# A change to a kernel

A Trainium2 kernel in raw Bass. Each change is traced through the code before it is run; then its result is given, and at the end why.

## The inputs

From the reference program:

~~~python
kernel_name = 'mk_xattn_ffn_d2_seqx_r8_b9f777'
~~~

The reference program's inputs, by name, type and shape:

~~~text
x: float32 [4, 256, 128]
ctx_1024: float32 [4, 256, 128]
L0_xattn_w_cq: float32 [128]
L0_xattn_b_cq: float32 []
L0_xattn_w_c: float32 [128]
L0_xattn_b_c: float32 []
L0_xattn_w_q: float32 [128]
L0_xattn_b_q: float32 []
L0_xattn_W_l: float32 [128, 512]
L0_xattn_b_l: float32 [128]
L0_ffn_Wg: float32 [128, 8]
L0_ffn_W1: float32 [8, 128, 256]
L0_ffn_W2: float32 [8, 128, 256]
L0_ffn_W3: float32 [8, 256, 128]
L1_xattn_W_q: float32 [128, 128]
L1_xattn_W_k: float32 [128, 128]
L1_xattn_W_v: float32 [128, 128]
L1_xattn_W_o: float32 [128, 128]
L1_xattn_b_o: float32 [128]
L1_ffn_kernel: bfloat16 [128, 128]
L1_ffn_input_scale: float32 [1]
L1_ffn_kernel_scale: float32 [1]
L1_ffn_bias: bfloat16 [128]
~~~

## The kernel

This version passes the check below. Parts that the changes do not touch are left out, as marked.

~~~python
import concourse.bass as bass
from concourse import mybir
from contextlib import ExitStack
P = 128
BATCH, SEQ = 4, 256
TOK = BATCH * SEQ
NT = TOK // P
TPB = SEQ // P
HALF = TOK // 2
TPH = NT // 2
E, HID = 8, 256
HB = HID // P
HALVES = ((0, TPH), (TPH, NT))
CHUNKS = ((0, TPH), (TPH, NT - TPB), (NT - TPB, NT))
UNITS = 2 * E
HEADS, HD = 16, 8
HPG = 4
G = HEADS // HPG
QUAD = 32
SHIFT_ROW = 24
WARM_UP = 8
EPS = 1e-5
ATT_SCALE = HD ** -0.5
C_AQ, C_AK, C_ONE, C_IOTA, C_ID = 0, 1, 2, 3, 3 + E
C_ZERO = C_IOTA
N_CONST = C_ID + P
S_WCQ, S_WQ, S_WC, S_B, S_SIN, S_SK, N_SMALL = 0, 1, 2, 3, 6, 7, 8
def build(nc, x_d, ctx_d, ctxT_d, small_d, const_d, wl_d, bl_d, wg_d, w12_d, w3_d,
          wq_d, wk_d, wv_d, wo_d, bo_d, fk_d, fb_d, rw_d, out_d):
    fp32, r32 = mybir.dt.float32, mybir.dt.float32r
    bf16, fp16 = mybir.dt.bfloat16, mybir.dt.float16
    i32, u32 = mybir.dt.int32, mybir.dt.uint32
    ALU = mybir.AluOpType
    ACT = mybir.ActivationFunctionType
    AX = mybir.AxisListType
    stack = ExitStack()
    with stack:
        def sb(name, shape, dt=fp32):
            return stack.enter_context(nc.sbuf_tensor(name, shape, dt))
        def sem(name):
            return stack.enter_context(nc.semaphore(name))
        def plain(ap):
            return ap.bitcast(fp32)
        const = sb("const", [P, N_CONST])
        small = sb("small", [P, N_SMALL])
        ident = const[:, C_ID:C_ID + P]
        ident16 = sb("ident16", [P, P], bf16)
        expo = sb("expo", [P, NT])
        wl = sb("wl", [P, 4, P])
        bl = sb("bl", [P, P])
# ... lines 51 to 54 left out
        w3raw = raw[:, E * 2 * HID:].rearrange("p (e c) -> p e c", e=E)
        WX = 2 * HID + HB * P
        wx = sb("wx", [P, E, 2, WX], r32)
        w12, w3 = wx[:, :, :, 0:2 * HID], wx[:, :, :, 2 * HID:WX]
        wxs = sb("wxs", [P, 2, 2, WX], r32)
        wqkraw = sb("wqkraw", [P, 2, G * P])
        wqk = sb("wqk", [P, 2, 2, G * P], r32)
# ... lines 62 to 67 left out
        xs = sb("xs", [P, NT, P])
        xn = sb("xn", [P, NT, P])
        xT = sb("xT", [P, 2, TOK], r32)
        ctx = sb("ctx", [P, NT, P])
        ctxT = sb("ctxT", [P, TOK])
        ctxTs = sb("ctxTs", [P, 2, TOK], r32)
        stats = sb("stats", [P, NT, 6])
        mv = sb("mv", [P, NT, 2])
        vpe = sb("vpe", [P, NT])
        rstd = sb("rstd", [P, NT])
        cT = sb("cT", [P, TOK])
        cpT = sb("cpT", [P, TOK])
        att = sb("att", [P, NT, SEQ])
        attT = sb("attT", [P, BATCH, TPB, SEQ])
        c2qT = cpT
        ccT = sb("ccT", [P, TOK])
        nmax = sb("nmax", [P, NT])
        rsum = sb("rsum", [P, NT])
        rinv = sb("rinv", [P, NT])
        bsum = sb("bsum", [P, 2])
        cv = sb("cv", [P, NT])
        bnmax = sb("bnmax", [1, BATCH])
        brow = ccT[0:1, :]
        bden = sb("bden", [1, 2 * BATCH])
        bcol = sb("bcol", [P, NT])
        q2c = sb("q2c", [P, BATCH])
        w14 = sb("w14", [P, BATCH, P])
        logit = sb("logit", [P, NT, E])
# ... lines 96 to 101 left out
        rwT = sb("rwT", [E, TOK])
        logitT = rwT
        rwb = sb("rwb", [P, 2, TOK])
        accT = cpT
        yw = ccT[:, :].rearrange("p (u t) -> p u t", u=2)
        att_flat = att[:, :, :].rearrange("p t q -> p (t q)")
        tanhs = att_flat[:, 0:TOK].rearrange("p (k t) -> p k t", k=HB)
# ... lines 109 to 117 left out
        N_PROBS = HPG * TPB * SEQ
# ... lines 119 to 128 left out
        nmr = sb("nmr", [P, NT])
# ... lines 130 to 137 left out
        kq = sb("kq", [P, P], bf16)
        kovf = sb("kovf", [P, P], fp16)
        kv, ke, kr = (bl[:, :], rwb[:, 0, 0:P], rwb[:, 0, P:2 * P])
        res = cT[:, :].rearrange("p (t d) -> p t d", t=NT)
        lone = {i: stack.enter_context(nc.psum_tensor(f"bank{i}", [P, 512], fp32)) for i in (0, 1, 2, 7)}
        pair = [stack.enter_context(nc.psum_tensor(f"banks{i}{i + 1}", [P, 1024], fp32)) for i in (3, 5)]
        bk = [lone[i] if i in lone else pair[(i - 3) // 2][:, 512 * ((i - 3) % 2):512 * ((i - 3) % 2 + 1)]
              for i in range(8)]
        names = """
          ld_x0 ld_x1 ld_ctx ld_const ld_small ld_bl ld_wl ld_wg ld_w12 ld_w3 ld_att stored setup ident16_s v_zero km_zero w12_hi w12_lo w3_hi w3_lo ctx_hi
          ctx_lo wqk_hi wqk_lo wg_hi wg_lo v_ps v_ev bl_added st1 ag1 ve1 rs1 ln1 st2 ag2 ve2 rs2 ln2 st3 ag3
          ve3 rs3 ln3 st4 ag4 ve4 rs4 ln4 ln4_act cT_ps cT_ev cpT_ev cw_ps s_ps s_max s_exp s_rinv s_norm aT_ps
          aT_ev c2q_ps c2q_ev cc_ev bsum_s cv_s row_ps row_max row_exp row_inv bcol_ps bcol_ev q2c_ps q2c_ev
          w14_s z_ps z_add xT_ps xT_hi xT_lo logitT_ps logitT_ev logit_ps logit_ev top_s topi_s gap_s gap_exp
          route_s w12_in0 w12_in1 w3_in0 w3_in1 rwT_ps rwT_ev rw_out rwb0 rwb1 uv_ps tanh_s gate_s hid_s hid_hi
          hid_lo y_ps y_w y_acc accT_ps moe_s x3T_ps x3T_hi x3T_lo early_ps proj_ps q_hi k_hi qs_s ks_s km_act
# ... lines 154 to 156 left out
        S = {n: sem(n) for n in names}
# ... lines 158 to 210 left out
        def _(pool):
# ... lines 212 to 217 left out
            def inverse_deviation(n, part, span):
                tiles = slice(*span)
                pool.wait_ge(S[f"ag{n}"], span[1])
                pool.tensor_scalar(vpe[:, tiles], mv[:, tiles, 1], EPS, None, ALU.add).then_inc(S[f"ve{n}"], 1)
                pool.wait_ge(S[f"ve{n}"], part + 1)
                pool.tensor_tensor(rstd[:, tiles], vpe[:, tiles], expo[:, tiles], ALU.pow).then_inc(S[f"rs{n}"], 1)
                pool.wait_ge(S[f"rs{n}"], part + 1)
            pool.wait_ge(S["setup"], 1)
            for h in range(2):
                inverse_deviation(1, h, HALVES[h])
            def w12_lo(*experts):
                for e in experts:
                    pool.wait_ge(S["w12_hi"], e + 1)
                    pool.tensor_tensor(w12[:, e, 1, :], w12raw[:, e, :], plain(w12[:, e, 0, :]), ALU.subtract)\
                        .then_inc(S["w12_lo"], 1)
            w12_lo(0, 1, 2, 3, 4, 5, 6, 7)
            for h in range(2):
                inverse_deviation(2, h, HALVES[h])
            pool.wait_ge(S["ln2"], NT)
            for e in range(0, E, 2):
                pool.wait_ge(S["w3_hi"], e // 2 + 1)
                pool.tensor_tensor(w3[:, e:e + 2, 1, :], w3raw[:, e:e + 2, :], plain(w3[:, e:e + 2, 0, :]),
                                   ALU.subtract).then_inc(S["w3_lo"], 1)
# ... lines 241 to 323 left out
        def _(act):
            act.dma_start(const[:, :], const_d).then_inc(S["ld_const"], 16)
            act.dma_start(small[:, :], small_d).then_inc(S["ld_small"], 16)
            act.dma_start(bl[:, :], bl_d).then_inc(S["ld_bl"], 16)
            act.dma_start(wg[:, :], wg_d).then_inc(S["ld_wg"], 16)
            act.wait_ge(S["ld_const"], 16)
            act.copy(ident16[:, :], ident).then_inc(S["ident16_s"], 1)
            for dst, src in ((wqkraw[:, 0, :], wq_d), (wqkraw[:, 1, :], wk_d), (wv[:, :], wv_d),
# ... lines 332 to 334 left out
            for h in range(2):
                cols = slice(h * HALF, (h + 1) * HALF)
                act.wait_ge(S["cT_ps"], h + 1)
                act.activation(cpT[:, cols], bk[h][:, :], ACT.Identity, scale=small[:, S_WCQ:S_WCQ + 1],
                               bias=small[:, S_WQ:S_WQ + 1]).then_inc(S["cpT_ev"], 1)
                act.copy(cT[:, cols], bk[h][:, :]).then_inc(S["cT_ev"], 1)
            def w12_hi(*experts):
                act.wait_ge(S["ld_w12"], 16)
                for e in experts:
                    act.copy(w12[:, e, 0, :], w12raw[:, e, :]).then_inc(S["w12_hi"], 1)
            def row_exp(b):
                act.wait_ge(S["row_max"], b // 2 + 1)
                c0 = (b % 2) * SEQ
                act.activation(brow[:, b * SEQ:(b + 1) * SEQ], bk[b // 2][0:1, c0:c0 + SEQ], ACT.Exp,
                               bias=bnmax[:, b:b + 1], accum_out=bden[:, b:b + 1]).then_inc(S["row_exp"], 1)
            def turned(b):
                act.wait_ge(S["aT_ps"], b + 1)
                act.copy(attT[:, b, :, :], bk[2 + b][:, :]).then_inc(S["aT_ev"], 1)
            for t in range(NT):
                act.wait_ge(S["s_max"], t // TPB + 1)
                c0 = (t % TPB) * SEQ
                act.activation(att[:, t, :], bk[2 + t // TPB][:, c0:c0 + SEQ], ACT.Exp,
                               bias=nmax[:, t:t + 1], accum_out=rsum[:, t:t + 1]).then_inc(S["s_exp"], 1)
            act.wait_ge(S["ld_wg"], 16)
            act.copy(wgs[:, 0, :], wg[:, :]).then_inc(S["wg_hi"], 1)
            w12_hi(0, 1)
            turned(0)
            turned(1)
            for b in range(BATCH):
                row_exp(b)
            act.wait_ge(S["ld_att"], 7 * 16)
            act.wait_ge(S["rs_s"], 2)
            act.wait_ge(S["bl_added"], 1)
            act.activation(kv, fk[:, :], ACT.Copy, scale=rs[:, 1:2]).then_inc(S["kv_s"], 1)
            turned(2)
            turned(3)
            def query_context(h):
                act.wait_ge(S["c2q_ps"], h + 1)
                act.copy(c2qT[:, h * HALF:(h + 1) * HALF], bk[h][:, :]).then_inc(S["c2q_ev"], 1)
            query_context(0)
            act.wait_ge(S["bcol_ps"], 1)
            act.copy(bcol[:, :], bk[7][:, 16:16 + NT]).then_inc(S["bcol_ev"], 1)
            w12_hi(2)
            query_context(1)
            act.wait_ge(S["q_s"], 1)
            act.activation(kovf[:, :], kr, ACT.Copy, scale=144.0).then_inc(S["kovf_s"], 1)
            w12_hi(3, 4)
            act.wait_ge(S["q2c_ps"], 1)
            act.copy(q2c[:, :], bk[7][:, 32:32 + BATCH]).then_inc(S["q2c_ev"], 1)
            w12_hi(5, 6, 7)
            act.wait_ge(S["ld_w3"], 16)
            for e in range(0, E, 2):
                act.copy(w3[:, e:e + 2, 0, :], w3raw[:, e:e + 2, :]).then_inc(S["w3_hi"], 1)
            act.copy(wqk[:, 0, :, :], wqkraw[:, :, :]).then_inc(S["wqk_hi"], 1)
            for h in range(2):
                act.wait_ge(S["v_ps"], h + 1)
                act.copy(vall[:, h * TPH:(h + 1) * TPH, :], bk[6 + h][:, :]).then_inc(S["v_ev"], 1)
            act.copy(ctxTs[:, 0, :], ctxT[:, :]).then_inc(S["ctx_hi"], 1)
            for h in range(2):
                act.wait_ge(S["xT_ps"], h + 1)
                act.copy(xT[:, 0, h * HALF:(h + 1) * HALF], bk[4 + h][:, :]).then_inc(S["xT_hi"], 1)
            def gates(n, first):
                for k in range(HB):
                    act.wait_ge(S["uv_ps"], HB * n + k + 1)
                    if not first:
                        act.wait_ge(S["gate_s"], HB * (n - 1) + k + 1)
                    act.activation(tanhs[:, k, :], bk[2 * k][:, :], ACT.Tanh, scale=0.5).then_inc(S["tanh_s"], 1)
# ... lines 402 to 427 left out
            def norm_hi(h):
                act.wait_ge(S["x3T_ps"], h + 1)
                act.copy(xT[:, 0, h * HALF:(h + 1) * HALF], bk[3 + h][:, :]).then_inc(S["x3T_hi"], 1)
            def queries_hi(m):
                if not (isinstance(m, int) and m == 0):
                    act.wait_ge(S["qs_s"], m)
                act.copy(hiQ.bitcast(r32), bk[0][:, 0:SEQ]).then_inc(S["q_hi"], 1)
# ... lines 435 to 439 left out
            def proj_hi(m):
                act.wait_ge(S["proj_ps"], m + 1)
                queries_hi(m)
                keys_hi(m)
# ... lines 444 to 457 left out
            def o_copy(m, g, bank=7):
                act.wait_ge(S["pv_ps"], m + 1)
                act.copy(os_[:, g, :], bk[bank][:, SEQ:2 * SEQ]).then_inc(S["o_ev"], 1)
# ... lines 461 to 542 left out
        def _(dve):
            def moments(n, span, ready):
                if n > 1 and span[0] == 0:
                    dve.wait_ge(S[f"ln{n - 1}"], NT)
                for t in range(*span):
                    ready(t)
                    dve.bn_stats(stats[:, t, :], xs[:, t, :]).then_inc(S[f"st{n}"], 1)
                for t in range(*span):
                    dve.wait_ge(S[f"st{n}"], t + 1)
                    dve.bn_aggr(mv[:, t, :], stats[:, t, :]).then_inc(S[f"ag{n}"], 1)
            def scaled(n, part, span, out=xn):
                dve.wait_ge(S[f"ag{n}"], span[1])
                dve.wait_ge(S[f"rs{n}"], part + 1)
                for t in range(*span):
                    dve.tensor_scalar(out[:, t, :], xs[:, t, :], mv[:, t, 0:1], rstd[:, t:t + 1],
                                      ALU.subtract, ALU.mult).then_inc(S[f"ln{n}"], 1)
            def norm(n, ready):
                for h in range(2):
                    moments(n, HALVES[h], ready)
                for h in range(2):
                    scaled(n, h, HALVES[h])
            norm(1, lambda t: dve.wait_ge(S[f"ld_x{t // TPH}"], 16))
            dve.wait_ge(S["ln1"], NT)
            dve.wait_ge(S["ld_bl"], 16)
            dve.tensor_tensor(xs[:, :, :], xs[:, :, :], bl[:, :].unsqueeze(1).broadcast_to([P, NT, P]),
                              ALU.add).then_inc(S["bl_added"], 1)
            dve.wait_ge(S["ld_small"], 16)
            dve.tensor_tensor(bsum[:, 0:1], small[:, S_B:S_B + 1], small[:, S_B + 1:S_B + 2], ALU.add)\
                .then_inc(S["bsum_s"], 1)
# ... lines 572 to 574 left out
            dve.reciprocal(rs[:, 0:2], small[:, S_SIN:S_SIN + 2]).then_inc(S["rs_s"], 1)
            dve.tensor_tensor(rs[:, 2:3], small[:, S_SIN:S_SIN + 1], small[:, S_SK:S_SK + 1], ALU.mult)\
                .then_inc(S["rs_s"], 1)
            def normed(b):
                for t in range(TPB * b, TPB * (b + 1)):
                    dve.wait_ge(S["s_exp"], t + 1)
                    dve.reciprocal(rinv[:, t:t + 1], rsum[:, t:t + 1]).then_inc(S["s_rinv"], 1)
                    dve.wait_ge(S["s_rinv"], t + 1)
                    dve.tensor_scalar(att[:, t, :], att[:, t, :], rinv[:, t:t + 1], None, ALU.mult)\
                        .then_inc(S["s_norm"], 1)
            for b in range(BATCH):
                dve.wait_ge(S["s_ps"], b + 1)
                dve.tensor_reduce(nmax[:, TPB * b:TPB * (b + 1)], bk[2 + b][:, :].rearrange("p (t q) -> p t q", t=TPB),
                                  AX.X, ALU.max, negate=True).then_inc(S["s_max"], 1)
                if b > 0:
                    normed(b - 1)
            dve.wait_ge(S["cw_ps"], 1)
            dve.wait_ge(S["s_max"], BATCH)
            dve.wait_ge(S["bsum_s"], 2)
            dve.scalar_tensor_tensor(cv[:, :], bk[7][:, 0:NT], bsum[:, 1:2], nmax[:, :], ALU.add, ALU.subtract)\
                .then_inc(S["cv_s"], 1)
            normed(BATCH - 1)
            for h in range(2):
                dve.wait_ge(S["row_ps"], h + 1)
                dve.tensor_reduce(bnmax[:, 2 * h:2 * h + 2], bk[h][0:1, :].rearrange("p (b c) -> p b c", b=2),
                                  AX.X, ALU.max, negate=True).then_inc(S["row_max"], 1)
            dve.wait_ge(S["row_exp"], BATCH)
            dve.reciprocal(bden[:, BATCH:2 * BATCH], bden[:, 0:BATCH]).then_inc(S["row_inv"], 1)
            dve.wait_ge(S["wg_hi"], 1)
            dve.tensor_tensor(wgs[:, 1, :], wg[:, :], plain(wgs[:, 0, :]), ALU.subtract).then_inc(S["wg_lo"], 1)
            def power_of_two(v, e, scaled_s, count, base):
                dve.wait_ge(S[scaled_s], count)
                dve.tensor_scalar(e.bitcast(i32), v.bitcast(i32), 0x7F800000, None, ALU.bitwise_and)\
                    .then_inc(S["f_s"], 1)
                dve.wait_ge(S["f_s"], base + 1)
                dve.tensor_scalar(e, e, 2.0 ** -6, 1.5 * 2.0 ** 20, ALU.max, ALU.mult).then_inc(S["f_s"], 1)
                dve.wait_ge(S["f_s"], base + 2)
            def round_to_power(v, e, q, base):
                dve.tensor_tensor(q, v, e, ALU.add).then_inc(S["r_s"], 1)
                dve.wait_ge(S["r_s"], base + 1)
                dve.tensor_tensor(q, q, e, ALU.subtract).then_inc(S["q_s"], 1)
            def overflowed(dst, q, ovf, q_s, q_count, ovf_s, count):
                dve.wait_ge(S[q_s], q_count)
                dve.wait_ge(S[ovf_s], count)
                dve.scalar_tensor_tensor(dst, ovf, 0.0, q, ALU.mult, ALU.add).then_inc(S["xq_s"], 1)
            power_of_two(kv, ke, "kv_s", 1, 0)
            round_to_power(kv, ke, kr, 0)
            overflowed(kq[:, :], kr, kovf[:, :], "q_s", 1, "kovf_s", 1)
            for h in range(2):
                cols = slice(h * HALF, (h + 1) * HALF)
                dve.wait_ge(S["c2q_ev"], h + 1)
                dve.tensor_tensor(ccT[:, cols], c2qT[:, cols], cT[:, cols], ALU.mult).then_inc(S["cc_ev"], 1)
                if h == 0:
                    dve.wait_ge(S["q2c_ev"], 1)
                    dve.wait_ge(S["ld_wl"], 16)
                    for b in range(BATCH):
                        dve.scalar_tensor_tensor(w14[:, b, :], wl[:, 3, :], q2c[:, b:b + 1], wl[:, 0, :], ALU.mult,
                                                 ALU.add).then_inc(S["w14_s"], 1)
            dve.wait_ge(S["bl_added"], 1)
            for h in range(2):
                dve.wait_ge(S["z_ps"], h + 1)
                dve.tensor_tensor(xs[:, h * TPH:(h + 1) * TPH, :], xs[:, h * TPH:(h + 1) * TPH, :],
                                  bk[4 + h][:, :].rearrange("p (t d) -> p t d", t=TPH), ALU.add)\
                    .then_inc(S["z_add"], 1)
                moments(2, HALVES[h], lambda t: dve.wait_ge(S["z_add"], h + 1))
            for h in range(2):
                scaled(2, h, HALVES[h])
            for h in range(2):
                cols = slice(h * HALF, (h + 1) * HALF)
                dve.wait_ge(S["xT_hi"], h + 1)
# ... lines 645 to 715 left out
            def sum_moments(h):
                moments(3, HALVES[h], lambda t: dve.wait_ge(S["moe_s"], h + 1))
# ... lines 718 to 826 left out
            def chunk_power(c):
                cols = slice(CHUNKS[c][0] * P, CHUNKS[c][1] * P)
                power_of_two(fv[:, cols], fe[:, cols], "fv_s", c + 1, 2 * (c + 1))
            def chunk_rounded(c):
                cols = slice(CHUNKS[c][0] * P, CHUNKS[c][1] * P)
                round_to_power(fv[:, cols], fe[:, cols], fq[:, cols], c)
            def chunk_overflowed(c):
                cols = slice(CHUNKS[c][0] * P, CHUNKS[c][1] * P)
                q_s, q_count = ("q_pool", 1) if c == 0 else ("q_s", c + 1)
                overflowed(xq[:, cols], fq[:, cols], fovf[:, cols], q_s, q_count, "ovf_s", c + 1)
# ... lines 837 to 855 left out
        def _(pe):
            def three(out, w, x, start, stop):
                pe.matmul(out, w[0], x[0], start=start, stop=False)
                pe.matmul(out, w[0], x[1], start=False, stop=False)
                return pe.matmul(out, w[1], x[0], start=False, stop=stop)
            def turn(ln, out, bank, h):
                for t in range(TPH):
                    pe.wait_ge(S[ln], h * TPH + t + 1)
                    ins = pe.transpose(bk[bank][:, t * P:(t + 1) * P], xn[:, h * TPH + t, :], ident)
                ins.then_inc(S[out], 1)
            pe.wait_ge(S["setup"], 1)
            for _ in range(WARM_UP):
                pe.matmul(bk[7][:, 0:SEQ], negm[:, 0, 0, :], negm[:, 1, :, :].rearrange("p t c -> p (t c)"),
                          start=True, stop=True)
            pe.wait_ge(S["ld_const"], 16)
            for h in range(2):
                turn("ln1", "cT_ps", h, h)
            pe.wait_ge(S["ld_ctx"], 32)
            def scores_of(b):
                pe.wait_ge(S["cpT_ev"], b // 2 + 1)
                for t in range(TPB):
                    tile = b * TPB + t
                    ins = pe.matmul(bk[2 + b][:, t * SEQ:(t + 1) * SEQ], cpT[:, tile * P:(tile + 1) * P],
                                    ctxT[:, b * SEQ:(b + 1) * SEQ], start=True, stop=True)
                ins.then_inc(S["s_ps"], 1)
            def attention_turned(b):
                pe.wait_ge(S["s_norm"], b * TPB + TPB)
                for t in range(TPB):
                    tile = b * TPB + t
                    for q in range(TPB):
                        ins = pe.transpose(bk[2 + b][:, q * SEQ + t * P:q * SEQ + (t + 1) * P],
                                           att[:, tile, q * P:(q + 1) * P], ident)
                ins.then_inc(S["aT_ps"], 1)
            for b in range(BATCH):
                scores_of(b)
            pe.wait_ge(S["cT_ev"], 2)
            for t in range(NT):
                ins = pe.matmul(bk[7][:, t:t + 1], cT[:, t * P:(t + 1) * P], small[:, S_WC:S_WC + 1],
                                start=True, stop=True)
            ins.then_inc(S["cw_ps"], 1)
            attention_turned(0)
            attention_turned(1)
            pe.wait_ge(S["cv_s"], 1)
            for h in range(2):
                for t in range(TPH):
                    ins = pe.matmul(bk[h][0:1, t * P:(t + 1) * P], cv[:, h * TPH + t:h * TPH + t + 1], ident,
                                    start=True, stop=True)
                ins.then_inc(S["row_ps"], 1)
            attention_turned(2)
            attention_turned(3)
            def context_to_query(b):
                pe.wait_ge(S["aT_ev"], b + 1)
                pe.wait_ge(S["row_exp"], TPB * (b // 2 + 1))
                for q in range(TPB):
                    ins = pe.matmul(bk[b // 2][:, (b % 2) * SEQ:(b % 2 + 1) * SEQ], ctx[:, b * TPB + q, :],
                                    attT[:, b, q, :], start=q == 0, stop=q == TPB - 1)
                if b % 2:
                    ins.then_inc(S["c2q_ps"], 1)
            context_to_query(0)
            context_to_query(1)
            pe.wait_ge(S["row_inv"], 1)
            for t in range(NT):
                b = t // TPB
                ins = pe.matmul(bk[7][:, 16 + t:17 + t], brow[:, t * P:(t + 1) * P],
                                bden[:, BATCH + b:BATCH + b + 1], start=True, stop=True)
            ins.then_inc(S["bcol_ps"], 1)
            context_to_query(2)
            context_to_query(3)
            pe.wait_ge(S["bcol_ev"], 1)
            for b in range(BATCH):
                for t in range(TPB):
                    tile = b * TPB + t
                    ins = pe.matmul(bk[7][:, 32 + b:33 + b], xn[:, tile, :], bcol[:, tile:tile + 1],
                                    start=t == 0, stop=t == TPB - 1)
            ins.then_inc(S["q2c_ps"], 1)
            pe.wait_ge(S["ld_wl"], 16)
            for h in range(2):
                pe.wait_ge(S["cc_ev"], h + 1)
                for t in range(TPH):
                    tile = h * TPH + t
                    b = tile // TPB
                    out = bk[4 + h][:, t * P:(t + 1) * P]
                    cols = slice(tile * P, (tile + 1) * P)
                    pe.matmul(out, c2qT[:, cols], wl[:, 1, :], start=True, stop=False)
                    pe.matmul(out, ccT[:, cols], wl[:, 2, :], start=False, stop=False)
                    pe.wait_ge(S["w14_s"], b + 1)
                    ins = pe.matmul(out, cT[:, cols], w14[:, b, :], start=False, stop=True)
                ins.then_inc(S["z_ps"], 1)
            pe.wait_ge(S["ld_att"], 7 * 16)
            pe.wait_ge(S["q2c_ev"], 1)
            for h in range(2):
                for t in range(TPH):
                    tile = h * TPH + t
# ... lines 949 to 1047 left out
            def turn_maxima(m, g):
                pe.wait_ge(S["s1_max"], 4 * (m + 1))
                for t in range(TPB):
                    ins = pe.transpose(bk[2][:, t * P:(t + 1) * P], negm[:, g % 2, t, :], ident)
                ins.then_inc(S["mT_ps"], 1)
# ... lines 1053 to 1073 left out
            def turn_outputs(b, t):
                for g in range(G):
                    ins = pe.transpose(bk[7 * t][:, g * P:(g + 1) * P], os_[:, g, t * P:(t + 1) * P], ident)
                ins.then_inc(S["oT_ps"], 1)
# ... lines 1078 to 1183 left out
def kernel(**inputs):
# ... lines 1185 to 1189 left out
    def rows(v):
        return np.ascontiguousarray(np.broadcast_to(v.reshape(1, -1), (P, v.size)))
    def tiles(v):
        return np.ascontiguousarray(v.reshape(NT, P, P).transpose(1, 0, 2))
    def stacked(w):
        out = np.zeros((P, G, HPG, 4, HD), w.dtype)
        out[:, :, :, 0:3, :] = w.reshape(P, G, HPG, 1, HD)
        return out.reshape(P, G * P)
    const = np.zeros((P, N_CONST), np.float32)
# ... lines 1199 to 1202 left out
    const[:, C_IOTA:C_IOTA + E] = np.arange(E)
    const[:, C_ID:C_ID + P] = np.eye(P)
    small = np.concatenate(
        [a["L0_xattn_w_cq"].reshape(P, 1), a["L0_xattn_w_q"].reshape(P, 1), a["L0_xattn_w_c"].reshape(P, 1),
         rows(a["L0_xattn_b_cq"]), rows(a["L0_xattn_b_c"]), rows(a["L0_xattn_b_q"]),
         rows(a["L1_ffn_input_scale"]), rows(a["L1_ffn_kernel_scale"])], axis=1)
    arrays = {
        "x": tiles(a["x"]), "ctx": tiles(a["ctx_1024"]), "ctxT": np.ascontiguousarray(a["ctx_1024"].reshape(TOK, P).T),
        "small": small, "const": const,
        "wl": np.ascontiguousarray(a["L0_xattn_W_l"].T.reshape(4, P, P).transpose(1, 0, 2)),
        "bl": rows(a["L0_xattn_b_l"]), "wg": a["L0_ffn_Wg"],
        "w12": np.ascontiguousarray(np.concatenate([a["L0_ffn_W1"], a["L0_ffn_W2"]], axis=2).transpose(1, 0, 2)),
# ... lines 1215 to 1219 left out
    args = [nc.dram_tensor(f"in_{k}", v.shape, mybir.dt.from_np(v.dtype), kind="ExternalInput").ap()
            for k, v in arrays.items()]
    out = nc.dram_tensor("out", (P, NT, P), mybir.dt.float32, kind="ExternalOutput").ap()
    routing = nc.dram_tensor("routing", (E, TOK), mybir.dt.float32, kind="Internal").ap()
# ... lines 1224 to 1227 left out
~~~

## The check

Each version is built for the chip and then run in the instruction-level simulator with its race detector on. The run must end, and the outputs must be finite and agree with the reference within bounds. A version can fail by a data race, a semaphore race, a deadlock, NaN or inf, wrong values, a read of memory that it has not written, or a refusal by the build. The simulator fills memory that was never written with NaN and refuses most reads of bytes that still belong to an earlier tile. The race detector takes semaphore waits and drains, with what follows from them, as order. Queue order serves between TensorE's matmuls and transposes, except in the row-tile case below; on another engine it does not order a compute instruction's write after an earlier compute instruction's read, whatever the distance. It also counts as data races, when nothing orders them, two engines on one PSUM bank and 32-partition quadrant, reads included; two matmuls from different row tiles of one tiling mode into one bank and quadrant; and two Pool instructions in which different Q7 cores both read or both write the same 16 partitions, the cores being counted from each operand's start partition. A wait on an engine's compute instruction covers its earlier compute instructions. Most reads of SBUF or PSUM bytes last written under another tensor's name are refused, padding included.

## Change 1, to the kernel above

~~~diff
--- before.py
+++ after.py
@@ -18,14 +18,14 @@
 G = HEADS // HPG
 QUAD = 32
 SHIFT_ROW = 24
-WARM_UP = 8
+WARM_UP = 6
 EPS = 1e-5
 ATT_SCALE = HD ** -0.5
 C_AQ, C_AK, C_ONE, C_IOTA, C_ID = 0, 1, 2, 3, 3 + E
 C_ZERO = C_IOTA
 N_CONST = C_ID + P
-S_WCQ, S_WQ, S_WC, S_B, S_SIN, S_SK, N_SMALL = 0, 1, 2, 3, 6, 7, 8
-def build(nc, x_d, ctx_d, ctxT_d, small_d, const_d, wl_d, bl_d, wg_d, w12_d, w3_d,
+S_WCQ, S_WQ, S_B, S_SIN, S_SK, N_SMALL = 0, 1, 2, 5, 6, 7
+def build(nc, x_d, ctx_d, ctxT_d, small_d, wc_d, const_d, wl_d, bl_d, wg_d, w12_d, w3_d,
           wq_d, wk_d, wv_d, wo_d, bo_d, fk_d, fb_d, rw_d, out_d):
     fp32, r32 = mybir.dt.float32, mybir.dt.float32r
     bf16, fp16 = mybir.dt.bfloat16, mybir.dt.float16
@@ -86,10 +86,10 @@
         rinv = sb("rinv", [P, NT])
         bsum = sb("bsum", [P, 2])
         cv = sb("cv", [P, NT])
-        bnmax = sb("bnmax", [1, BATCH])
-        brow = ccT[0:1, :]
-        bden = sb("bden", [1, 2 * BATCH])
-        bcol = sb("bcol", [P, NT])
+        cw = sb("cw", [P, NT])
+        bnmax = sb("bnmax", [BATCH, 1])
+        bden = sb("bden", [BATCH, 2])
+        bcol = sb("bcol", [P, TPB, BATCH])
         q2c = sb("q2c", [P, BATCH])
         w14 = sb("w14", [P, BATCH, P])
         logit = sb("logit", [P, NT, E])
@@ -102,6 +102,8 @@
         rwT = sb("rwT", [E, TOK])
         logitT = rwT
         rwb = sb("rwb", [P, 2, TOK])
+        brow, bnorm = rwb[0:BATCH, 1, 0:SEQ], rwb[0:BATCH, 1, SEQ:2 * SEQ]
+        wc = rwb[:, 1, 2 * SEQ:2 * SEQ + P]
         accT = cpT
         yw = ccT[:, :].rearrange("p (u t) -> p u t", u=2)
         att_flat = att[:, :, :].rearrange("p t q -> p (t q)")
@@ -144,10 +146,10 @@
         bk = [lone[i] if i in lone else pair[(i - 3) // 2][:, 512 * ((i - 3) % 2):512 * ((i - 3) % 2 + 1)]
               for i in range(8)]
         names = """
-          ld_x0 ld_x1 ld_ctx ld_const ld_small ld_bl ld_wl ld_wg ld_w12 ld_w3 ld_att stored setup ident16_s v_zero km_zero w12_hi w12_lo w3_hi w3_lo ctx_hi
-          ctx_lo wqk_hi wqk_lo wg_hi wg_lo v_ps v_ev bl_added st1 ag1 ve1 rs1 ln1 st2 ag2 ve2 rs2 ln2 st3 ag3
-          ve3 rs3 ln3 st4 ag4 ve4 rs4 ln4 ln4_act cT_ps cT_ev cpT_ev cw_ps s_ps s_max s_exp s_rinv s_norm aT_ps
-          aT_ev c2q_ps c2q_ev cc_ev bsum_s cv_s row_ps row_max row_exp row_inv bcol_ps bcol_ev q2c_ps q2c_ev
+          ld_x0 ld_x1 ld_ctx ld_const ld_small ld_wc nm2 mr2 ld_bl ld_wl ld_wg ld_w12 ld_w3 ld_att stored setup ident16_s v_zero km_zero w12_hi w12_lo w3_hi w3_lo ctx_hi
+          ctx_lo wqk_hi wqk_lo wg_hi wg_lo v_ps v_ev bl_added stats_s var_s ag1 rs1 ln1  ag2  rs2 ln2  ag3
+           rs3 ln3  ag4  rs4 ln4 ln4_act cT_ps cT_ev cpT_ev cw_s wl0_ps s_ps s_max s_exp s_rinv s_norm aT_ps
+          aT_ev c2q_ps c2q_ev cc_ev bsum_s cv_s row_ps row_max row_exp row_inv row_norm bcol_ps bcol_ev q2c_ps q2c_ev
           w14_s z_ps z_add xT_ps xT_hi xT_lo logitT_ps logitT_ev logit_ps logit_ev top_s topi_s gap_s gap_exp
           route_s w12_in0 w12_in1 w3_in0 w3_in1 rwT_ps rwT_ev rw_out rwb0 rwb1 uv_ps tanh_s gate_s hid_s hid_hi
           hid_lo y_ps y_w y_acc accT_ps moe_s x3T_ps x3T_hi x3T_lo early_ps proj_ps q_hi k_hi qs_s ks_s km_act
@@ -218,22 +220,36 @@
             def inverse_deviation(n, part, span):
                 tiles = slice(*span)
                 pool.wait_ge(S[f"ag{n}"], span[1])
-                pool.tensor_scalar(vpe[:, tiles], mv[:, tiles, 1], EPS, None, ALU.add).then_inc(S[f"ve{n}"], 1)
-                pool.wait_ge(S[f"ve{n}"], part + 1)
+                pool.tensor_scalar(vpe[:, tiles], mv[:, tiles, 1], EPS, None, ALU.add).then_inc(S["var_s"], 1)
+                pool.wait_ge(S["var_s"], 2 * (n - 1) + part + 1)
                 pool.tensor_tensor(rstd[:, tiles], vpe[:, tiles], expo[:, tiles], ALU.pow).then_inc(S[f"rs{n}"], 1)
                 pool.wait_ge(S[f"rs{n}"], part + 1)
             pool.wait_ge(S["setup"], 1)
             for h in range(2):
                 inverse_deviation(1, h, HALVES[h])
+            def normed(b):
+                pool.wait_ge(S["s_rinv"], b + 1)
+                for t in range(TPB * b, TPB * (b + 1)):
+                    pool.tensor_scalar(att[:, t, :], att[:, t, :], rinv[:, t:t + 1], None, ALU.mult)\
+                        .then_inc(S["s_norm"], 1)
+            for b in range(BATCH):
+                normed(b)
+            def negative_mean(part, span):
+                tiles = slice(*span)
+                inverse_deviation(2, part, span)
+                pool.tensor_scalar(nmr[:, tiles], mv[:, tiles, 0], -1.0, None, ALU.mult).then_inc(S["nm2"], 1)
+                pool.wait_ge(S["nm2"], part + 1)
+                pool.tensor_tensor(nmr[:, tiles], nmr[:, tiles], rstd[:, tiles], ALU.mult).then_inc(S["mr2"], 1)
             def w12_lo(*experts):
                 for e in experts:
                     pool.wait_ge(S["w12_hi"], e + 1)
                     pool.tensor_tensor(w12[:, e, 1, :], w12raw[:, e, :], plain(w12[:, e, 0, :]), ALU.subtract)\
                         .then_inc(S["w12_lo"], 1)
-            w12_lo(0, 1, 2, 3, 4, 5, 6, 7)
-            for h in range(2):
-                inverse_deviation(2, h, HALVES[h])
-            pool.wait_ge(S["ln2"], NT)
+            w12_lo(0, 1, 2, 3, 4, 5)
+            negative_mean(0, HALVES[0])
+            w12_lo(6)
+            negative_mean(1, HALVES[1])
+            w12_lo(7)
             for e in range(0, E, 2):
                 pool.wait_ge(S["w3_hi"], e // 2 + 1)
                 pool.tensor_tensor(w3[:, e:e + 2, 1, :], w3raw[:, e:e + 2, :], plain(w3[:, e:e + 2, 0, :]),
@@ -324,6 +340,7 @@
         def _(act):
             act.dma_start(const[:, :], const_d).then_inc(S["ld_const"], 16)
             act.dma_start(small[:, :], small_d).then_inc(S["ld_small"], 16)
+            act.dma_start(wc, wc_d).then_inc(S["ld_wc"], 16)
             act.dma_start(bl[:, :], bl_d).then_inc(S["ld_bl"], 16)
             act.dma_start(wg[:, :], wg_d).then_inc(S["ld_wg"], 16)
             act.wait_ge(S["ld_const"], 16)
@@ -337,62 +354,73 @@
                 act.wait_ge(S["cT_ps"], h + 1)
                 act.activation(cpT[:, cols], bk[h][:, :], ACT.Identity, scale=small[:, S_WCQ:S_WCQ + 1],
                                bias=small[:, S_WQ:S_WQ + 1]).then_inc(S["cpT_ev"], 1)
-                act.copy(cT[:, cols], bk[h][:, :]).then_inc(S["cT_ev"], 1)
             def w12_hi(*experts):
                 act.wait_ge(S["ld_w12"], 16)
                 for e in experts:
                     act.copy(w12[:, e, 0, :], w12raw[:, e, :]).then_inc(S["w12_hi"], 1)
-            def row_exp(b):
-                act.wait_ge(S["row_max"], b // 2 + 1)
-                c0 = (b % 2) * SEQ
-                act.activation(brow[:, b * SEQ:(b + 1) * SEQ], bk[b // 2][0:1, c0:c0 + SEQ], ACT.Exp,
-                               bias=bnmax[:, b:b + 1], accum_out=bden[:, b:b + 1]).then_inc(S["row_exp"], 1)
             def turned(b):
                 act.wait_ge(S["aT_ps"], b + 1)
                 act.copy(attT[:, b, :, :], bk[2 + b][:, :]).then_inc(S["aT_ev"], 1)
+            def query_context(h):
+                act.wait_ge(S["c2q_ps"], h + 1)
+                act.copy(c2qT[:, h * HALF:(h + 1) * HALF], bk[h][:, :]).then_inc(S["c2q_ev"], 1)
             for t in range(NT):
                 act.wait_ge(S["s_max"], t // TPB + 1)
                 c0 = (t % TPB) * SEQ
                 act.activation(att[:, t, :], bk[2 + t // TPB][:, c0:c0 + SEQ], ACT.Exp,
                                bias=nmax[:, t:t + 1], accum_out=rsum[:, t:t + 1]).then_inc(S["s_exp"], 1)
+            w12_hi(0)
+            turned(2)
+            act.wait_ge(S["row_max"], 1)
+            act.activation(brow, bk[6][0:BATCH, 0:SEQ], ACT.Exp, bias=bnmax[:, :], accum_out=bden[:, 0:1])\
+                .then_inc(S["row_exp"], 1)
+            turned(3)
+            act.wait_ge(S["row_inv"], 1)
+            act.activation(bnorm, brow, ACT.Copy, scale=bden[:, 1:2]).then_inc(S["row_norm"], 1)
+            query_context(0)
+            w12_hi(1)
+            act.wait_ge(S["bcol_ps"], 1)
+            act.copy(bcol[:, :, :], bk[7][:, 0:TPB * BATCH].rearrange("p (t b) -> p t b", t=TPB))\
+                .then_inc(S["bcol_ev"], 1)
             act.wait_ge(S["ld_wg"], 16)
             act.copy(wgs[:, 0, :], wg[:, :]).then_inc(S["wg_hi"], 1)
-            w12_hi(0, 1)
-            turned(0)
-            turned(1)
-            for b in range(BATCH):
-                row_exp(b)
             act.wait_ge(S["ld_att"], 7 * 16)
             act.wait_ge(S["rs_s"], 2)
             act.wait_ge(S["bl_added"], 1)
             act.activation(kv, fk[:, :], ACT.Copy, scale=rs[:, 1:2]).then_inc(S["kv_s"], 1)
-            turned(2)
-            turned(3)
-            def query_context(h):
-                act.wait_ge(S["c2q_ps"], h + 1)
-                act.copy(c2qT[:, h * HALF:(h + 1) * HALF], bk[h][:, :]).then_inc(S["c2q_ev"], 1)
-            query_context(0)
-            act.wait_ge(S["bcol_ps"], 1)
-            act.copy(bcol[:, :], bk[7][:, 16:16 + NT]).then_inc(S["bcol_ev"], 1)
+            query_context(1)
             w12_hi(2)
-            query_context(1)
+            act.wait_ge(S["q2c_ps"], 1)
+            act.copy(q2c[:, :], bk[7][:, 16:16 + BATCH]).then_inc(S["q2c_ev"], 1)
+            w12_hi(3, 4, 5)
             act.wait_ge(S["q_s"], 1)
             act.activation(kovf[:, :], kr, ACT.Copy, scale=144.0).then_inc(S["kovf_s"], 1)
-            w12_hi(3, 4)
-            act.wait_ge(S["q2c_ps"], 1)
-            act.copy(q2c[:, :], bk[7][:, 32:32 + BATCH]).then_inc(S["q2c_ev"], 1)
-            w12_hi(5, 6, 7)
+            w12_hi(6, 7)
             act.wait_ge(S["ld_w3"], 16)
-            for e in range(0, E, 2):
-                act.copy(w3[:, e:e + 2, 0, :], w3raw[:, e:e + 2, :]).then_inc(S["w3_hi"], 1)
-            act.copy(wqk[:, 0, :, :], wqkraw[:, :, :]).then_inc(S["wqk_hi"], 1)
-            for h in range(2):
+            def third_hi(*pairs):
+                for i in pairs:
+                    act.copy(w3[:, 2 * i:2 * i + 2, 0, :], w3raw[:, 2 * i:2 * i + 2, :]).then_inc(S["w3_hi"], 1)
+            def scaled(h):
+                act.wait_ge(S["mr2"], h + 1)
+                for t in range(*HALVES[h]):
+                    act.activation(xn[:, t, :], xs[:, t, :], ACT.Identity, scale=rstd[:, t:t + 1],
+                                   bias=nmr[:, t:t + 1]).then_inc(S["ln2"], 1)
+            def values_out(h):
                 act.wait_ge(S["v_ps"], h + 1)
                 act.copy(vall[:, h * TPH:(h + 1) * TPH, :], bk[6 + h][:, :]).then_inc(S["v_ev"], 1)
-            act.copy(ctxTs[:, 0, :], ctxT[:, :]).then_inc(S["ctx_hi"], 1)
-            for h in range(2):
+            def normed_hi(h):
                 act.wait_ge(S["xT_ps"], h + 1)
                 act.copy(xT[:, 0, h * HALF:(h + 1) * HALF], bk[4 + h][:, :]).then_inc(S["xT_hi"], 1)
+            third_hi(0, 1)
+            scaled(0)
+            values_out(0)
+            normed_hi(0)
+            values_out(1)
+            scaled(1)
+            third_hi(2, 3)
+            normed_hi(1)
+            act.copy(ctxTs[:, 0, :], ctxT[:, :]).then_inc(S["ctx_hi"], 1)
+            act.copy(wqk[:, 0, :, :], wqkraw[:, :, :]).then_inc(S["wqk_hi"], 1)
             def gates(n, first):
                 for k in range(HB):
                     act.wait_ge(S["uv_ps"], HB * n + k + 1)
@@ -546,9 +574,9 @@
                     dve.wait_ge(S[f"ln{n - 1}"], NT)
                 for t in range(*span):
                     ready(t)
-                    dve.bn_stats(stats[:, t, :], xs[:, t, :]).then_inc(S[f"st{n}"], 1)
+                    dve.bn_stats(stats[:, t, :], xs[:, t, :]).then_inc(S["stats_s"], 1)
                 for t in range(*span):
-                    dve.wait_ge(S[f"st{n}"], t + 1)
+                    dve.wait_ge(S["stats_s"], NT * (n - 1) + t + 1)
                     dve.bn_aggr(mv[:, t, :], stats[:, t, :]).then_inc(S[f"ag{n}"], 1)
             def scaled(n, part, span, out=xn):
                 dve.wait_ge(S[f"ag{n}"], span[1])
@@ -562,10 +590,25 @@
                 for h in range(2):
                     scaled(n, h, HALVES[h])
             norm(1, lambda t: dve.wait_ge(S[f"ld_x{t // TPH}"], 16))
-            dve.wait_ge(S["ln1"], NT)
-            dve.wait_ge(S["ld_bl"], 16)
-            dve.tensor_tensor(xs[:, :, :], xs[:, :, :], bl[:, :].unsqueeze(1).broadcast_to([P, NT, P]),
-                              ALU.add).then_inc(S["bl_added"], 1)
+            def keep(h):
+                dve.wait_ge(S["cpT_ev"], h + 1)
+                dve.tensor_copy(cT[:, h * HALF:(h + 1) * HALF], bk[h][:, :]).then_inc(S["cT_ev"], 1)
+            def score_max(b):
+                dve.wait_ge(S["s_ps"], b + 1)
+                dve.tensor_reduce(nmax[:, TPB * b:TPB * (b + 1)], bk[2 + b][:, :].rearrange("p (t q) -> p t q", t=TPB),
+                                  AX.X, ALU.max, negate=True).then_inc(S["s_max"], 1)
+            def inverse_sum(b):
+                dve.wait_ge(S["s_exp"], TPB * (b + 1))
+                dve.reciprocal(rinv[:, TPB * b:TPB * (b + 1)], rsum[:, TPB * b:TPB * (b + 1)]).then_inc(S["s_rinv"], 1)
+            def weighed(*tiles):
+                dve.wait_ge(S["ln1"], NT)
+                dve.wait_ge(S["ld_wc"], 16)
+                for t in tiles:
+                    dve.tensor_tensor_reduce(ccT[:, t * P:(t + 1) * P], xn[:, t, :], wc, 1.0, 0.0, ALU.mult, ALU.add,
+                                             cw[:, t:t + 1]).then_inc(S["cw_s"], 1)
+            def turned(b):
+                dve.wait_ge(S["aT_ps"], b + 1)
+                dve.tensor_copy(attT[:, b, :, :], bk[2 + b][:, :]).then_inc(S["aT_ev"], 1)
             dve.wait_ge(S["ld_small"], 16)
             dve.tensor_tensor(bsum[:, 0:1], small[:, S_B:S_B + 1], small[:, S_B + 1:S_B + 2], ALU.add)\
                 .then_inc(S["bsum_s"], 1)
@@ -575,31 +618,36 @@
             dve.reciprocal(rs[:, 0:2], small[:, S_SIN:S_SIN + 2]).then_inc(S["rs_s"], 1)
             dve.tensor_tensor(rs[:, 2:3], small[:, S_SIN:S_SIN + 1], small[:, S_SK:S_SK + 1], ALU.mult)\
                 .then_inc(S["rs_s"], 1)
-            def normed(b):
-                for t in range(TPB * b, TPB * (b + 1)):
-                    dve.wait_ge(S["s_exp"], t + 1)
-                    dve.reciprocal(rinv[:, t:t + 1], rsum[:, t:t + 1]).then_inc(S["s_rinv"], 1)
-                    dve.wait_ge(S["s_rinv"], t + 1)
-                    dve.tensor_scalar(att[:, t, :], att[:, t, :], rinv[:, t:t + 1], None, ALU.mult)\
-                        .then_inc(S["s_norm"], 1)
-            for b in range(BATCH):
-                dve.wait_ge(S["s_ps"], b + 1)
-                dve.tensor_reduce(nmax[:, TPB * b:TPB * (b + 1)], bk[2 + b][:, :].rearrange("p (t q) -> p t q", t=TPB),
-                                  AX.X, ALU.max, negate=True).then_inc(S["s_max"], 1)
-                if b > 0:
-                    normed(b - 1)
-            dve.wait_ge(S["cw_ps"], 1)
+            keep(0)
+            score_max(0)
+            weighed(0)
+            keep(1)
+            score_max(1)
+            inverse_sum(0)
+            score_max(2)
+            weighed(1)
+            inverse_sum(1)
+            score_max(3)
+            turned(0)
+            weighed(2, 3)
+            inverse_sum(2)
+            turned(1)
+            weighed(4, 5)
+            inverse_sum(3)
+            weighed(6, 7)
+            dve.wait_ge(S["cw_s"], NT)
             dve.wait_ge(S["s_max"], BATCH)
             dve.wait_ge(S["bsum_s"], 2)
-            dve.scalar_tensor_tensor(cv[:, :], bk[7][:, 0:NT], bsum[:, 1:2], nmax[:, :], ALU.add, ALU.subtract)\
+            dve.scalar_tensor_tensor(cv[:, :], cw[:, :], bsum[:, 1:2], nmax[:, :], ALU.add, ALU.subtract)\
                 .then_inc(S["cv_s"], 1)
-            normed(BATCH - 1)
-            for h in range(2):
-                dve.wait_ge(S["row_ps"], h + 1)
-                dve.tensor_reduce(bnmax[:, 2 * h:2 * h + 2], bk[h][0:1, :].rearrange("p (b c) -> p b c", b=2),
-                                  AX.X, ALU.max, negate=True).then_inc(S["row_max"], 1)
-            dve.wait_ge(S["row_exp"], BATCH)
-            dve.reciprocal(bden[:, BATCH:2 * BATCH], bden[:, 0:BATCH]).then_inc(S["row_inv"], 1)
+            dve.wait_ge(S["row_ps"], 1)
+            dve.tensor_reduce(bnmax[:, :], bk[6][0:BATCH, 0:SEQ], AX.X, ALU.max, negate=True)\
+                .then_inc(S["row_max"], 1)
+            dve.wait_ge(S["row_exp"], 1)
+            dve.reciprocal(bden[:, 1:2], bden[:, 0:1]).then_inc(S["row_inv"], 1)
+            dve.wait_ge(S["ld_bl"], 16)
+            dve.tensor_tensor(xs[:, :, :], xs[:, :, :], bl[:, :].unsqueeze(1).broadcast_to([P, NT, P]),
+                              ALU.add).then_inc(S["bl_added"], 1)
             dve.wait_ge(S["wg_hi"], 1)
             dve.tensor_tensor(wgs[:, 1, :], wg[:, :], plain(wgs[:, 0, :]), ALU.subtract).then_inc(S["wg_lo"], 1)
             def power_of_two(v, e, scaled_s, count, base):
@@ -617,19 +665,20 @@
                 dve.wait_ge(S[q_s], q_count)
                 dve.wait_ge(S[ovf_s], count)
                 dve.scalar_tensor_tensor(dst, ovf, 0.0, q, ALU.mult, ALU.add).then_inc(S["xq_s"], 1)
-            power_of_two(kv, ke, "kv_s", 1, 0)
-            round_to_power(kv, ke, kr, 0)
-            overflowed(kq[:, :], kr, kovf[:, :], "q_s", 1, "kovf_s", 1)
-            for h in range(2):
+            def product(h):
                 cols = slice(h * HALF, (h + 1) * HALF)
                 dve.wait_ge(S["c2q_ev"], h + 1)
-                dve.tensor_tensor(ccT[:, cols], c2qT[:, cols], cT[:, cols], ALU.mult).then_inc(S["cc_ev"], 1)
-                if h == 0:
-                    dve.wait_ge(S["q2c_ev"], 1)
-                    dve.wait_ge(S["ld_wl"], 16)
-                    for b in range(BATCH):
-                        dve.scalar_tensor_tensor(w14[:, b, :], wl[:, 3, :], q2c[:, b:b + 1], wl[:, 0, :], ALU.mult,
-                                                 ALU.add).then_inc(S["w14_s"], 1)
+                dve.tensor_tensor(ccT[:, cols], bk[h][:, :], cT[:, cols], ALU.mult).then_inc(S["cc_ev"], 1)
+            product(0)
+            power_of_two(kv, ke, "kv_s", 1, 0)
+            product(1)
+            dve.wait_ge(S["q2c_ev"], 1)
+            dve.wait_ge(S["wl0_ps"], 1)
+            dve.wait_ge(S["ld_wl"], 16)
+            for b in range(BATCH):
+                dve.scalar_tensor_tensor(w14[:, b, :], wl[:, 3, :], q2c[:, b:b + 1], bk[7][:, SEQ:SEQ + P], ALU.mult,
+                                         ALU.add).then_inc(S["w14_s"], 1)
+            round_to_power(kv, ke, kr, 0)
             dve.wait_ge(S["bl_added"], 1)
             for h in range(2):
                 dve.wait_ge(S["z_ps"], h + 1)
@@ -637,8 +686,7 @@
                                   bk[4 + h][:, :].rearrange("p (t d) -> p t d", t=TPH), ALU.add)\
                     .then_inc(S["z_add"], 1)
                 moments(2, HALVES[h], lambda t: dve.wait_ge(S["z_add"], h + 1))
-            for h in range(2):
-                scaled(2, h, HALVES[h])
+            overflowed(kq[:, :], kr, kovf[:, :], "q_s", 1, "kovf_s", 1)
             for h in range(2):
                 cols = slice(h * HALF, (h + 1) * HALF)
                 dve.wait_ge(S["xT_hi"], h + 1)
@@ -868,9 +916,6 @@
                 pe.matmul(bk[7][:, 0:SEQ], negm[:, 0, 0, :], negm[:, 1, :, :].rearrange("p t c -> p (t c)"),
                           start=True, stop=True)
             pe.wait_ge(S["ld_const"], 16)
-            for h in range(2):
-                turn("ln1", "cT_ps", h, h)
-            pe.wait_ge(S["ld_ctx"], 32)
             def scores_of(b):
                 pe.wait_ge(S["cpT_ev"], b // 2 + 1)
                 for t in range(TPB):
@@ -886,63 +931,65 @@
                         ins = pe.transpose(bk[2 + b][:, q * SEQ + t * P:q * SEQ + (t + 1) * P],
                                            att[:, tile, q * P:(q + 1) * P], ident)
                 ins.then_inc(S["aT_ps"], 1)
-            for b in range(BATCH):
+            turn("ln1", "cT_ps", 0, 0)
+            pe.wait_ge(S["ld_ctx"], 32)
+            scores_of(0)
+            turn("ln1", "cT_ps", 1, 1)
+            for b in range(1, BATCH):
                 scores_of(b)
-            pe.wait_ge(S["cT_ev"], 2)
-            for t in range(NT):
-                ins = pe.matmul(bk[7][:, t:t + 1], cT[:, t * P:(t + 1) * P], small[:, S_WC:S_WC + 1],
-                                start=True, stop=True)
-            ins.then_inc(S["cw_ps"], 1)
-            attention_turned(0)
-            attention_turned(1)
-            pe.wait_ge(S["cv_s"], 1)
-            for h in range(2):
-                for t in range(TPH):
-                    ins = pe.matmul(bk[h][0:1, t * P:(t + 1) * P], cv[:, h * TPH + t:h * TPH + t + 1], ident,
-                                    start=True, stop=True)
-                ins.then_inc(S["row_ps"], 1)
-            attention_turned(2)
-            attention_turned(3)
+            pe.wait_ge(S["ld_wl"], 16)
+            pe.matmul(bk[7][:, SEQ:SEQ + P], ident, wl[:, 0, :], start=True, stop=True).then_inc(S["wl0_ps"], 1)
             def context_to_query(b):
                 pe.wait_ge(S["aT_ev"], b + 1)
-                pe.wait_ge(S["row_exp"], TPB * (b // 2 + 1))
+                pe.wait_ge(S["cT_ev"], b // 2 + 1)
                 for q in range(TPB):
                     ins = pe.matmul(bk[b // 2][:, (b % 2) * SEQ:(b % 2 + 1) * SEQ], ctx[:, b * TPB + q, :],
                                     attT[:, b, q, :], start=q == 0, stop=q == TPB - 1)
                 if b % 2:
                     ins.then_inc(S["c2q_ps"], 1)
+            attention_turned(0)
+            attention_turned(1)
             context_to_query(0)
+            attention_turned(2)
             context_to_query(1)
-            pe.wait_ge(S["row_inv"], 1)
-            for t in range(NT):
-                b = t // TPB
-                ins = pe.matmul(bk[7][:, 16 + t:17 + t], brow[:, t * P:(t + 1) * P],
-                                bden[:, BATCH + b:BATCH + b + 1], start=True, stop=True)
+            pe.wait_ge(S["cv_s"], 1)
+            for t in range(TPB):
+                ins = pe.matmul(bk[6][0:BATCH, t * P:(t + 1) * P], cv[:, t:NT:TPB], ident, start=True, stop=True)
+            ins.then_inc(S["row_ps"], 1)
+            context_to_query(2)
+            attention_turned(3)
+            context_to_query(3)
+            pe.wait_ge(S["row_norm"], 1)
+            for t in range(TPB):
+                ins = pe.transpose(bk[7][:, t * BATCH:(t + 1) * BATCH], bnorm[:, t * P:(t + 1) * P],
+                                   ident[0:BATCH, 0:BATCH])
             ins.then_inc(S["bcol_ps"], 1)
-            context_to_query(2)
-            context_to_query(3)
-            pe.wait_ge(S["bcol_ev"], 1)
-            for b in range(BATCH):
-                for t in range(TPB):
-                    tile = b * TPB + t
-                    ins = pe.matmul(bk[7][:, 32 + b:33 + b], xn[:, tile, :], bcol[:, tile:tile + 1],
-                                    start=t == 0, stop=t == TPB - 1)
-            ins.then_inc(S["q2c_ps"], 1)
-            pe.wait_ge(S["ld_wl"], 16)
-            for h in range(2):
+            def queried(h):
                 pe.wait_ge(S["cc_ev"], h + 1)
                 for t in range(TPH):
                     tile = h * TPH + t
-                    b = tile // TPB
                     out = bk[4 + h][:, t * P:(t + 1) * P]
                     cols = slice(tile * P, (tile + 1) * P)
                     pe.matmul(out, c2qT[:, cols], wl[:, 1, :], start=True, stop=False)
                     pe.matmul(out, ccT[:, cols], wl[:, 2, :], start=False, stop=False)
-                    pe.wait_ge(S["w14_s"], b + 1)
-                    ins = pe.matmul(out, cT[:, cols], w14[:, b, :], start=False, stop=True)
+            def contexted(h):
+                for t in range(TPH):
+                    tile = h * TPH + t
+                    pe.wait_ge(S["w14_s"], tile // TPB + 1)
+                    ins = pe.matmul(bk[4 + h][:, t * P:(t + 1) * P], cT[:, tile * P:(tile + 1) * P],
+                                    w14[:, tile // TPB, :], start=False, stop=True)
                 ins.then_inc(S["z_ps"], 1)
+            pe.wait_ge(S["bcol_ev"], 1)
+            for b in range(BATCH):
+                for t in range(TPB):
+                    ins = pe.matmul(bk[7][:, 16 + b:17 + b], xn[:, b * TPB + t, :], bcol[:, t, b:b + 1],
+                                    start=t == 0, stop=t == TPB - 1)
+            ins.then_inc(S["q2c_ps"], 1)
+            queried(0)
+            queried(1)
+            for h in range(2):
+                contexted(h)
             pe.wait_ge(S["ld_att"], 7 * 16)
-            pe.wait_ge(S["q2c_ev"], 1)
             for h in range(2):
                 for t in range(TPH):
                     tile = h * TPH + t
@@ -1203,12 +1250,12 @@
     const[:, C_IOTA:C_IOTA + E] = np.arange(E)
     const[:, C_ID:C_ID + P] = np.eye(P)
     small = np.concatenate(
-        [a["L0_xattn_w_cq"].reshape(P, 1), a["L0_xattn_w_q"].reshape(P, 1), a["L0_xattn_w_c"].reshape(P, 1),
+        [a["L0_xattn_w_cq"].reshape(P, 1), a["L0_xattn_w_q"].reshape(P, 1),
          rows(a["L0_xattn_b_cq"]), rows(a["L0_xattn_b_c"]), rows(a["L0_xattn_b_q"]),
          rows(a["L1_ffn_input_scale"]), rows(a["L1_ffn_kernel_scale"])], axis=1)
     arrays = {
         "x": tiles(a["x"]), "ctx": tiles(a["ctx_1024"]), "ctxT": np.ascontiguousarray(a["ctx_1024"].reshape(TOK, P).T),
-        "small": small, "const": const,
+        "small": small, "wc": rows(a["L0_xattn_w_c"]), "const": const,
         "wl": np.ascontiguousarray(a["L0_xattn_W_l"].T.reshape(4, P, P).transpose(1, 0, 2)),
         "bl": rows(a["L0_xattn_b_l"]), "wg": a["L0_ffn_Wg"],
         "w12": np.ascontiguousarray(np.concatenate([a["L0_ffn_W1"], a["L0_ffn_W2"]], axis=2).transpose(1, 0, 2)),
~~~

### Trace

1. Hunks in order, with no judgement yet.
 - `WARM_UP` goes from 8 to 6; `small` loses one column; `wc` is a new input.
 - `cw` [128,8] is new. `bnmax`, `bden` and `bcol` are reshaped. `brow`, `bnorm` and `wc` become slices of `rwb[:, 1]`.
 - Semaphores `st1..4`, `ve1..4` and `cw_ps` go; `stats_s`, `var_s`, `cw_s`, `wl0_ps`, `ld_wc`, `nm2`, `mr2` and `row_norm` come.
 - Pool: cumulative `var_s`; takes over `normed(b)`; computes `nmr`; `w12_lo` is interleaved.
 - ACT: no cT copy; `turned(2)` and `turned(3)` only; one row exp on bank 6; `bnorm`; q2c at bank 7 columns 16:20; layer-norm 2 scaling.
 - DVE: `keep`, `inverse_sum`, `weighed`, `turned(0)` and `turned(1)`; `bl` add later; `product` from PSUM; `w14` from bank 7.
 - PE: cw matmuls gone; `wl0` product; reordered attention; `row_ps` in bank 6; transposed bcol; z split into `queried` and `contexted`.
 - Host: `wc` array added.

2. Constants and counts. Eight semaphore names come and nine go, so the pool does not grow. `stats_s` waits are 8(n-1)+t+1: 1 for the first tile of norm 1, 8 for its last, 9 for the first of norm 2. All printed increments are on DVE. Both close by counting on one engine.

3. `weighed`. Do `xn` and `wc` hold data? `dve.wait_ge(S["ln1"], NT)` and `ld_wc` at 16 precede it, and the DMA writes `rwb` under that name. Its scratch in `ccT` is followed by `product`, and `dve.wait_ge(S["cw_s"], NT)` lies between. All eight tiles 0, 1, 2-3, 4-5, 6-7 are covered. Closed.

4. Banks 0 and 1. PE's turn writes bank h, ACT reads it, and `keep(h)` waits `cpT_ev` h+1, so the two readers are serial. `context_to_query` waits `cT_ev` b//2+1 before overwriting. Later ACT reads bank h, `product(h)` waits `c2q_ev` h+1, and PE resumes through `cc_ev`. Closed.

5. `normed` on Pool. `s_rinv` b+1 follows `s_exp` 2(b+1), so the ACT writes to `att` are finished. For b=2, PE waits `s_norm` 6, which Pool meets after DVE's third `s_rinv`. Both operands are in SBUF, so Pool may take them. Closed.

6. Bank 7. The `wl0` product is at columns 256:384, bcol at 0:8, q2c at 16:20. PE waits `bcol_ev` before q2c; ACT reads after `q2c_ps`; DVE's `w14` waits `q2c_ev` and reads one PSUM input beside SBUF ones. The removed PE wait on `q2c_ev` is implied by `w14_s` 4 in `contexted(1)`. Closed.

7. `aT_ev`. It formerly had one incrementing engine. Now DVE's `turned(0)`, `turned(1)` and ACT's `turned(2)`, `turned(3)` all increment it. PE order is `attention_turned(0)`, `attention_turned(1)`, `context_to_query(0)`, `attention_turned(2)`, `context_to_query(1)`. First trip: `aT_ev >= 1`. ACT cannot supply it, because `aT_ps` 3 comes from `attention_turned(2)`, behind that wait on PE's queue, and `turned(1)` follows `turned(0)` on DVE.

8. Second trip: can `aT_ev >= 2` be met without `turned(1)`? `attention_turned(2)` is issued before this wait and raises `aT_ps` to 3, releasing ACT's `turned(2)`. `attention_turned(2)` needs `s_norm` 6, hence `s_rinv` 3 from `inverse_sum(2)`. On DVE the sequence is `weighed(2, 3)`, `inverse_sum(2)`, `turned(1)`, so `inverse_sum(2)` says nothing of the later copy. The counts 1 + 1 can therefore be `turned(0)` plus ACT's `turned(2)`. PE would then read `attT[:, 1]` while DVE still writes it. Pool, PE and ACT work makes the ACT increment probably later in time, but nothing orders the two. That is a semaphore race on this wait, with an unordered read of `attT` behind it.

9. Third trip: `aT_ev >= 3` in `context_to_query(2)`. `turned(3)` needs `attention_turned(3)`, which PE issues afterwards, so three increments mean 0, 1 and 2. The fourth wait needs all four. Only the second is ambiguous.

10. Row path. `cv[:, t:NT:TPB]` gives four columns, t=0: tiles 0, 2, 4, 6; t=1: 1, 3, 5, 7. Output rows are batches. DVE takes the max, ACT the exp, DVE the reciprocal, ACT `bnorm`, each through its semaphore. Read of `brow` by the second ACT instruction follows `row_inv`, which followed `row_exp`. Bank 6 has serial users. Closed.

11. z split. `queried(0)` runs t=0..3 in bank 4, each with `start=True` then `start=False`, at columns 0, 128, 256, 384. The Trainium skill's PSUM page states that a first matmul clears the written bits of the whole 2 KiB bank over the quadrants written. Formerly each tile closed before the next start. Now t=1's start clears the bits of columns 0:128 while tile 0 is still open, and t=3's clears those of tiles 0, 1 and 2. `contexted(0)` then issues `start=False` on tile 0: its bits are clear, so the `cT` by `w14` product overwrites the two earlier products. Only tile 3, and tile 7 in bank 5, keep their sum.

12. Deadlock check. ACT's `kv` waits `bl_added`, which DVE issues after `row_inv`; ACT gave `row_exp` before. `kovf` waits `q_s`, after `w14`; ACT copies q2c before that wait. `scaled(0)` waits `mr2`, fed by Pool after `w12_lo(5)`, whose `w12_hi` precedes. No printed cycle. The PE lines after `ld_att` are partly left out, so the order of `v_ps` against `xT_ps` is not judged.

13. Weighing. Two faults stand. The z overwrite is certain. The `aT_ev` fault is met earlier, in `context_to_query(1)`; the detector works from order rather than from lucky timing, and two engines' unordered increments can satisfy that wait. The forecast is a semaphore race first, with wrong values as the next candidate and a data race on `attT` the third.

Verdict before the run: it fails with a semaphore race (chance of passing: 3 in 100).

### Result

The version failed with a semaphore race.

~~~text
SemaphoreRace: Activation (I-543) increments semaphore 158:aT_ev from 2 to 3 and is not ordered after PE (I-2046)'s wait for it >= 2, which can be met by DVE (I-1127) (incremented it to 2) and also by this update: on hardware the wait may pass after either.
~~~

## Trying a fix

Step 8 found it: I-2046 is the second wait, `aT_ev >= 2`; I-1127 is DVE's `turned(1)`, I-543 ACT's `turned(2)`. ACT must count both DVE copies before incrementing; PE's order stays. Step 11's repeated `start=True` is mended too.

~~~diff
--- before.py
+++ after.py
@@ -361,4 +361,5 @@
             def turned(b):
                 act.wait_ge(S["aT_ps"], b + 1)
+                act.wait_ge(S["aT_ev"], 2)
                 act.copy(attT[:, b, :, :], bk[2 + b][:, :]).then_inc(S["aT_ev"], 1)
             def query_context(h):
@@ -971,5 +972,5 @@
                     out = bk[4 + h][:, t * P:(t + 1) * P]
                     cols = slice(tile * P, (tile + 1) * P)
-                    pe.matmul(out, c2qT[:, cols], wl[:, 1, :], start=True, stop=False)
+                    pe.matmul(out, c2qT[:, cols], wl[:, 1, :], start=t == 0, stop=False)
                     pe.matmul(out, ccT[:, cols], wl[:, 2, :], start=False, stop=False)
             def contexted(h):
~~~

ACT's increments now follow both DVE increments, so neither can stand in for `turned(1)`, and the total stays 4. No cycle appears: DVE's `turned(1)` needs `aT_ps` 2 and `s_exp` 6, both given before ACT's new wait. In each z bank the one start clears all bits; later tiles overwrite once, then add. The left-out lines after `ld_att` remain the main risk, for the order of `v_ps` and `xT_ps` or a reused buffer. Chance of passing: 80 in 100.

The patched version stopped with an error in the simulator.

~~~text
RuntimeError: I-2100: start=False matmul into banks34 outside an open accumulation group in that PSUM bank (none started, already stopped, or the data belongs to another group): missing start=True?
~~~

### A second try, on top of the first

The new message names no `aT_ev` race. The start part of the first patch fell short: with `start=t == 0`, the simulator refuses a `start=False` matmul, I-2100, into banks34, which holds bank 4. The refused line is likely the `c2qT` product of t=1, whose columns no start has named; a later tile in `contexted(0)`, after tile 0's `stop=True`, would meet the same rule. Starting every tile in `queried` is no cure, because each start clears the bank's bits under open tiles, as step 11 recounts. So each bank may hold one open tile. The repair keeps tile 0 of each bank ahead of `w14`, and lets each later tile start only after the one before has stopped. This undoes the split for tiles 1 to 3 only, where it is the fault.

~~~diff
--- before.py
+++ after.py
@@ -966,14 +966,16 @@
                                    ident[0:BATCH, 0:BATCH])
             ins.then_inc(S["bcol_ps"], 1)
-            def queried(h):
+            def queried(h, *parts):
                 pe.wait_ge(S["cc_ev"], h + 1)
-                for t in range(TPH):
+                for t in parts:
                     tile = h * TPH + t
                     out = bk[4 + h][:, t * P:(t + 1) * P]
                     cols = slice(tile * P, (tile + 1) * P)
-                    pe.matmul(out, c2qT[:, cols], wl[:, 1, :], start=t == 0, stop=False)
+                    pe.matmul(out, c2qT[:, cols], wl[:, 1, :], start=True, stop=False)
                     pe.matmul(out, ccT[:, cols], wl[:, 2, :], start=False, stop=False)
             def contexted(h):
                 for t in range(TPH):
+                    if t > 0:
+                        queried(h, t)
                     tile = h * TPH + t
                     pe.wait_ge(S["w14_s"], tile // TPB + 1)
@@ -987,6 +989,6 @@
                                     start=t == 0, stop=t == TPB - 1)
             ins.then_inc(S["q2c_ps"], 1)
-            queried(0)
-            queried(1)
+            queried(0, 0)
+            queried(1, 0)
             for h in range(2):
                 contexted(h)
~~~

Every tile is again one group of three products, opened by its own start and closed before the next start in its bank. Banks 4 and 5 each have tile 0 open at once, but in separate banks. The `cc_ev` waits still precede their reads, and `z_ps` still comes twice, after t=3. No semaphore count changes. Remaining risk lies in left-out consumers and in faults that the earlier stop hid. Chance of passing: 85 in 100.

The patched version passed the check.

The run confirms both patches together; the patched version was not run on a chip. They cure both faults but add more order than needed: ACT's third copy waits for DVE's second, and six of eight tiles lose the split. "ACT must count both DVE copies" is too strong: counting ACT's copies apart would do. "likely the `c2qT` product of t=1" is false, and "each bank may hold one open tile" does not follow, as shown below.

## Why change 1 failed

One rule decides the race: another update that could meet a wait must be ordered after that wait, or after the updates that the wait counted. In the starting kernel every `aT_ev` increment came from ACT, in queue order.

The first try's refusal follows a second rule: in the simulator, each of this kernel's `start=False` matmuls needs an open group in its bank. Counted along PE's queue from I-2046, with one number for each wait, matmul or transpose that is issued, tile 1's product in `contexted(0)` would be I-2099 before the first try. ACT's added wait is printed once but issued twice, in `turned(2)` and `turned(3)`, so the plain count gives I-2101, one more than the message's I-2100. The number alone therefore does not fix the matmul, but the `c2qT` product of t=1 in `queried(0)` would be I-2083, far too early. In `contexted(0)`, tile 0's product still has its group open, so tile 1's product, just after tile 0's `stop=True`, is the first that fits the message. So the `queried` products of tiles 1 to 3 had been accepted under the one start. The Trainium skill's PSUM page says that the last-matmul flag changes nothing on trn2, so this refusal is the simulator's.

A chip can be harmed by the race: an early pass lets PE read `attT[:, 1]` while DVE may still be writing it. The Trainium skill's architecture page calls unsynchronised access a real hazard. How often it would happen is not run.

The trace in hindsight. The forecast was right. Steps 7 and 8 decided it, and step 9's claim that only the second wait is ambiguous also holds. Step 8's "probably later in time" is a guess about timing, and step 12 leaves the order of `v_ps` against `xT_ps` to left-out lines. Step 11's second fault was not run in its own form, since the check stopped first and the first try already changed the starts. The patched version does not have it: each tile's three products are finished before the next start in that bank.

To carry over. When copies that feed one counting semaphore are split between two engines, check for each wait whether the other engine's increment can be released before the copy that the count is meant to cover. When accumulation groups in one PSUM bank are interleaved, recheck both where the bank's group starts and where it stops.
